# A change to a kernel

A Trainium2 kernel in raw Bass. Each change is traced through the code before it is run; then its result is given, and at the end why.

## The inputs

The reference program's inputs, by name, type and shape:

~~~text
x: float32 [5120, 64]
adj: float32 [5120, 5120]
L0_gnn_W_u: float32 [64, 64]
L0_gnn_diag_u: float32 [2048]
L0_gnn_par_u: float32 [2]
L0_gnn_W_i: float32 [64, 64]
L0_gnn_diag_i: float32 [3072]
L0_gnn_par_i: float32 [2]
L0_gnn_ln_gamma: float32 [64]
L0_gnn_ln_beta: float32 [64]
L1_gnn_t: float32 [1]
L2_gnn_weight: float32 [4, 64, 64]
L2_gnn_bias: float32 [64]
L3_gnn_W: float32 [128, 64]
L3_gnn_b: float32 [64]
~~~

## The kernel

This version passes the check below.

~~~python
from contextlib import ExitStack
import concourse.bass as bass
from concourse import mybir
P = 128
D = 64
BW = 512
Q = BW // P
N = 5120
NB = N // BW
NT = N // P
CH = 2 * Q
NC = NT // CH
NU = 2048
EPS = 1e-5
A_SLOTS = 5
SLOTS = A_SLOTS + NB
ORDER = [8, 9, 6, 7, 4, 5, 2, 3, 0, 1]
T_BANKS = (6, 7)
V_BANK = 5
ACC_BANKS = (5, 4, 3)
P1_BANK = 2
HT_BANK, AUX_BANK = 1, 0
ODD, EVEN, H1 = range(3)
ALU = mybir.AluOpType
F32 = mybir.dt.float32
AX = mybir.AxisListType
def half_rows(m):
    return list(range(NB)) if m % 2 else [0] + list(range(NB - 2, 0, -1)) if m == 4 else list(range(NB - 2, -1, -1))
def half_cols(m, i):
    return list(range(i)) if m % 2 else list(range(1, NB)) if (m, i) == (4, 0) else list(range(NB - 1, i, -1))
def end_order(n):
    if n % 2 == 0:
        return list(range(NB))
    return [0] + list(range(NB - 1, 0, -1)) if n == 5 else list(range(NB - 1, -1, -1))
PANELS = [(m, i) for m in range(5) for i in half_rows(m)]
def ended(n, i):
    return NB * (n - 2) + end_order(n).index(i) + 1
def saved(m, i):
    return (NB - 1) * m + (i if m % 2 else NB - 2 - i) + 1
def l_count(m, i):
    return NB * (m // 2) + i + 1
def plan_blocks():
    use, release, told = [], {}, {}
    n_off = 0
    for m, i in PANELS:
        cols = half_cols(m, i)
        if m % 2:
            cols.insert(len(cols) - 1 if m == 1 and cols else len(cols), i)
        for j in cols:
            use.append((m, i, j))
            if j != i:
                n_off += 1
                release[m, i, j], told[m, i, j] = len(use), ("blk_used", n_off)
        if m % 2 and i:
            release[m, i - 1, i - 1], told[m, i - 1, i - 1] = len(use), ("defer_done", l_count(m, i - 1))
        if (m, i) == (1, NB - 1):
            release[1, i, i], told[1, i, i] = len(use), ("defer_done", l_count(1, i))
        if (m, i) == (4, 0):
            release[3, NB - 1, NB - 1], told[3, NB - 1, NB - 1] = len(use), ("defer_done", l_count(3, NB - 1))
    holds = {s: (0, s, NB - 1) for s in range(NB - 1)}
    free_at = {s: release[holds[s]] for s in holds}
    wait = {s: told[holds[s]] for s in holds}
    free_at[NB - 1], wait[NB - 1] = -1, ("av_step", NC * (NB - 1) + 1)
    for s in range(NB, NB + A_SLOTS):
        free_at[s], wait[s] = -2, ("gathered", 0)
    plan = {b: (s, 0, None) for s, b in holds.items()}
    loads = {s: 0 for s in range(SLOTS)}
    for at, b in enumerate(use):
        if b in plan:
            continue
        s = min(free_at, key=lambda k: free_at[k])
        assert free_at[s] <= at
        loads[s] += 1
        plan[b] = (s, loads[s], wait[s])
        free_at[s], wait[s] = release[b], told[b]
    return use, plan, {b: t[1] for b, t in told.items() if t[0] == "blk_used"}
def graph_layers(nc, x, adj, W_u, diag_u, par_u, W_i, diag_i, par_i, ln_gamma, ln_beta, t, cheb_w, cheb_b,
                 sage_w, sage_b, out):
    with ExitStack() as ctx:
        def sb(name, shape):
            return ctx.enter_context(nc.sbuf_tensor(name, shape, F32))
        def sem(name):
            return ctx.enter_context(nc.semaphore(name))
        turned = nc.dram_tensor("turned", [NB, NB, P, Q * BW], F32).ap()
        pool = sb("pool", [P, SLOTS, Q, BW])
        X = sb("X", [P, NT, D])
        S = sb("S", [P, NT, 3, D])
        part = sb("part", [P, NB, BW])
        yT = sb("yT", [P, 2, BW])
        y1 = sb("y1", [P, 2, BW])
        hT = sb("hT", [D, 2, BW])
        g = sb("g", [P, 2, CH, D])
        tmp = sb("tmp", [P, CH, D])
        tmp2 = sb("tmp2", [P, CH, D])
        st1 = sb("st1", [P, CH])
        st2 = sb("st2", [P, CH])
        vT = yT
        minus_half = sb("minus_half", [P, CH])
        v_rows = part[:, 1, 0:Q * D].rearrange("p (q d) -> p q d", q=Q)
        w_ui = part[0:D, 2, 0:2 * D].rearrange("p (k d) -> p k d", k=2)
        diag_rows = part[0:NT, 3, 0:P]
        wc = part[:, 4, 0:4 * D].rearrange("p (k d) -> p k d", k=4)
        rowsum = sb("rowsum", [P, NT])
        rs_part = sb("rs_part", [P, NB, Q])
        rdeg = sb("rdeg", [P, NT])
        ident = sb("ident", [P, P])
        fold = sb("fold", [P, D])
        pars = sb("pars", [P, 4])
        cpar = sb("cpar", [P, 2])
        cdiag = sb("cdiag", [P, NT])
        gamma8 = sb("gamma8", [P, D])
        beta = sb("beta", [P, D])
        b_cheb = sb("b_cheb", [P, D])
        b_sage = sb("b_sage", [P, D])
        r_end = sb("r_end", [P, 2 * D])
        r_w3 = sb("r_w3", [P, D])
        r_aux = sb("r_aux", [D, D])
        r_sage = sb("r_sage", [P, D])
        r_sage_aux = sb("r_sage_aux", [D, 2, D])
        ps = ctx.enter_context(nc.psum_tensor("ps", [P, 8, BW], F32))
        x_in = [sem(f"x_in{m}") for m in range(NC)]
        small_in = sem("small_in")
        consts_step = sem("consts_step")
        consts = sem("consts")
        zeros = sem("zeros")
        a_in = [sem(f"a_in{s}") for s in range(A_SLOTS)]
        b_out = [sem(f"b_out{s}") for s in range(NB)]
        diag_turned = sem("diag_turned")
        h0_ready = sem("h0_ready")
        h0_turned = sem("h0_turned")
        h0_copied = sem("h0_copied")
        h0_w = sem("h0_w")
        e_ready = sem("e_ready")
        residual = sem("residual")
        acc_zero = sem("acc_zero")
        t_ready = sem("t_ready")
        even_copied = sem("even_copied")
        odd_copied = sem("odd_copied")
        a_summed = sem("a_summed")
        rs_added = sem("rs_added")
        v_done = sem("v_done")
        vt_copied = sem("vt_copied")
        v_turned = sem("v_turned")
        v_ready = sem("v_ready")
        av_step = sem("av_step")
        gt_copied = sem("gt_copied")
        g_turned = sem("g_turned")
        g_ready = sem("g_ready")
        h_ready = sem("h_ready")
        h1_kept = sem("h1_kept")
        blk_in = [sem(f"blk_in{s}") for s in range(SLOTS)]
        blk_used = sem("blk_used")
        acc_done = sem("acc_done")
        defer_done = sem("defer_done")
        part_saved = sem("part_saved")
        p1_done = sem("p1_done")
        y1_ready = sem("y1_ready")
        y1_upper = sem("y1_upper")
        y_ready = sem("y_ready")
        y_upper = sem("y_upper")
        rows_ready = sem("rows_ready")
        rows_read = sem("rows_read")
        op_ready = sem("op_ready")
        ht_done = sem("ht_done")
        ht_copied = sem("ht_copied")
        aux_done = sem("aux_done")
        aux_read = sem("aux_read")
        fin_step = sem("fin_step")
        out_done = sem("out_done")
        dve_step = sem("dve_step")
        root_asked = sem("root_asked")
        root_done = sem("root_done")
        use, plan, used_no = plan_blocks()
        def block(s):
            return pool[:, s, :, :]
        def flat(s):
            return pool[:, s, :, :].rearrange("p q i -> p (q i)")
        def lane(odd):
            return slice(D, 2 * D) if odd else slice(0, D)
        def turned_panel(J, n):
            if isinstance(J, int):
                return turned[J, n]
            return turned.rearrange("a n p f -> (a n p) f")[bass.ds(J * (NB * P) + n * P, P), :]
        def h_chunk(j):
            return NC - j // 2
        block_ctx = ctx.enter_context(nc.Block())
        def store_out(sp, i):
            sp.wait_ge(fin_step, end_order(5).index(i) + 1)
            dst = out[i * BW:(i + 1) * BW, :].rearrange("(q p) d -> p q d", p=P)
            sp.dma_start(dst, X[:, Q * i:Q * i + Q, :]).then_inc(out_done, 16)
        @block_ctx.sync
        def _(sp):
            def load_a(J, k, first, j=0):
                s, n = k % A_SLOTS, ORDER[k]
                rows = adj[n * BW:(n + 1) * BW, 0 if first else BW:]
                src = rows[:, bass.ts(J if first else j, BW)].rearrange("(q p) j -> p q j", p=P)
                if not (first and k < A_SLOTS):
                    sp.wait_ge(t_ready, Q * (NB * J + k - A_SLOTS + 1))
                    sp.wait_ge(a_summed, NB * J + k - A_SLOTS + 1)
                sp.dma_start(block(NB + s), src).then_inc(a_in[s], 16)
            def load_x(m):
                xr = x.rearrange("(t p) d -> p t d", p=P)
                sp.dma_start(X[:, CH * m:CH * m + CH, :], xr[:, CH * m:CH * m + CH, :]).then_inc(x_in[m], 16)
            load_x(NC - 1)
            sp.dma_start(w_ui[:, 0, :], W_u).then_inc(small_in, 16)
            sp.dma_start(w_ui[:, 1, :], W_i).then_inc(small_in, 16)
            sp.dma_start(diag_rows[0:NU // P, :], diag_u.rearrange("(t p) -> t p", p=P)).then_inc(small_in, 16)
            sp.dma_start(diag_rows[NU // P:, :], diag_i.rearrange("(t p) -> t p", p=P)).then_inc(small_in, 16)
            sp.dma_start(pars[:, 0:2], par_u.partition_broadcast(P)).then_inc(small_in, 16)
            sp.dma_start(pars[:, 2:4], par_i.partition_broadcast(P)).then_inc(small_in, 16)
            sp.dma_start(gamma8[:, :], ln_gamma.partition_broadcast(P)).then_inc(small_in, 16)
            sp.dma_start(beta[:, :], ln_beta.partition_broadcast(P)).then_inc(small_in, 16)
            sp.dma_start(b_cheb[:, :], cheb_b.partition_broadcast(P)).then_inc(small_in, 16)
            sp.dma_start(b_sage[:, :], sage_b.partition_broadcast(P)).then_inc(small_in, 16)
            for h in range(2):
                sp.dma_start(wc[lane(h), :, :], cheb_w.rearrange("k i o -> i k o")).then_inc(small_in, 16)
                sp.dma_start(r_sage[lane(h), :], sage_w[D:, :]).then_inc(small_in, 16)
            sp.dma_start(r_sage_aux[:, :, :], sage_w.rearrange("(k i) o -> i k o", k=2)).then_inc(small_in, 16)
            for k in range(NB):
                load_a(0, k, True)
                if k % 2 == 0 and k // 2 + 1 < NC:
                    load_x(NC - 2 - k // 2)
            with sp.Fori(0, NB - 1) as j:
                for k in range(NB):
                    load_a(j + 1, k, False, j)
            for s in range(NB):
                sp.wait_ge(b_out[s], 16 * NB)
            for m, i, j in use:
                s, nth, wait = plan[m, i, j]
                if not nth:
                    continue
                if wait and wait[0] == "gathered":
                    sp.wait_ge(t_ready, Q * NB * NB)
                    sp.wait_ge(a_summed, NB * NB)
                else:
                    sp.wait_ge({"av_step": av_step, "blk_used": blk_used, "defer_done": defer_done}[wait[0]], wait[1])
                sp.dma_start(flat(s), turned[j, i]).then_inc(blk_in[s], 16)
            for i in end_order(5):
                store_out(sp, i)
            sp.wait_ge(out_done, 16 * NB)
        @block_ctx.gpsimd
        def _(pool_eng):
            steps = [0]
            def step(ins):
                steps[0] += 1
                ins.then_inc(consts_step, 1)
                pool_eng.wait_ge(consts_step, steps[0])
            nc.gpsimd.memset(part[:, 0, :], 0.0).then_inc(zeros, 1)
            step(nc.gpsimd.memset(ident[:, :], 0.0))
            step(nc.gpsimd.affine_select(out=ident[:, :], in_=ident[:, :], compare_op=ALU.not_equal, fill=1.0,
                                         base=0, pattern=[[-1, P]], channel_multiplier=1))
            nc.gpsimd.tensor_tensor(fold[:, :], ident[:, 0:D], ident[:, D:P], ALU.add).then_inc(consts, 1)
            pool_eng.wait_ge(consts, 1)
            pool_eng.wait_ge(small_in, 16 * 15)
            step(nc.gpsimd.tensor_tensor(r_end[lane(0), D:], wc[lane(0), 2, :], wc[lane(0), 2, :], ALU.add))
            step(nc.gpsimd.tensor_tensor(r_end[lane(1), D:], wc[lane(1), 1, :], wc[lane(1), 3, :], ALU.subtract))
            step(nc.gpsimd.tensor_tensor(r_w3[lane(1), :], wc[lane(1), 3, :], wc[lane(1), 3, :], ALU.add))
            step(nc.gpsimd.tensor_tensor(r_aux[:, :], wc[lane(0), 0, :], wc[lane(0), 2, :], ALU.subtract))
            step(nc.gpsimd.memset(minus_half[:, :], -0.5))
            nc.gpsimd.tensor_copy(r_end[:, 0:D], fold[:, :]).then_inc(consts, 1)
            for k in range(4 * NC + 2 * NB):
                if k == NC:
                    pool_eng.wait_ge(h0_ready, NC)
                    step(nc.gpsimd.tensor_tensor(X[:, :, :], X[:, :, :], S[:, :, EVEN, :], ALU.add))
                    nc.gpsimd.tensor_tensor(X[:, :, :], X[:, :, :], beta[:, :].unsqueeze(1).to_broadcast([P, NT, D]),
                                            ALU.add).then_inc(residual, 1)
                m2 = st2[:, 0:CH if k < 4 * NC else Q]
                pool_eng.wait_ge(root_asked, k + 1)
                nc.gpsimd.tensor_tensor(m2, m2, minus_half[:, 0:m2.shape[1]], ALU.pow).then_inc(root_done, 1)
        @block_ctx.tensor
        def _(pe):
            mm = nc.tensor.matmul
            def turn_h0(s):
                m = NC - 1 - s
                pe.wait_ge(h0_ready, s + 1)
                for k in range(CH):
                    ins = nc.tensor.transpose(ps[0:D, k // Q, (k % Q) * P:(k % Q + 1) * P],
                                              S[:, CH * m + k, EVEN, :], ident[:, :])
                ins.then_inc(h0_turned, 1)
                pe.wait_ge(h0_copied, s + 1)
                if s:
                    pe.wait_ge(e_ready, s)
                for k in range(CH):
                    ins = mm(ps[:, 2, D * k:D * k + D], hT[:, k // Q, (k % Q) * P:(k % Q + 1) * P],
                             w_ui[:, int(m >= NU // (CH * P)), :], start=True, stop=True)
                ins.then_inc(h0_w, 1)
            def add_v(J, k):
                pe.wait_ge(a_in[k % A_SLOTS], 16 * (2 * J + k // A_SLOTS + 1))
                for q in range(Q):
                    ins = mm(ps[lane(q % 2), V_BANK, :], S[:, Q * ORDER[k] + q, ODD, :], pool[:, NB + k % A_SLOTS, q, :],
                             start=(k == 0 and q < 2), stop=(k == NB - 1 and q >= 2), skip_group_check=True)
                if k == NB - 1:
                    ins.then_inc(v_done, 1)
            def turn_tiles(J, k, g, first):
                for qj in (2 * g, 2 * g + 1):
                    c = Q * k + qj
                    if c >= 2 or not first:
                        pe.wait_ge((even_copied, odd_copied)[c % 2], 2 * NB * J + c // 2)
                    for qi in range(Q):
                        ins = nc.tensor.transpose(ps[:, T_BANKS[c % 2], qi * P:(qi + 1) * P],
                                                  pool[:, NB + k % A_SLOTS, qi, qj * P:(qj + 1) * P], ident[:, :])
                    ins.then_inc(t_ready, 1)
            def turn_v(J):
                pe.wait_ge(even_copied, 2 * NB * J + 2 * NB - 1)
                pe.wait_ge(vt_copied, J + 1)
                for q in range(Q):
                    ins = mm(ps[:, T_BANKS[0], D * q:D * q + D], vT[:, 0, q * P:(q + 1) * P], fold[:, :],
                             start=True, stop=True)
                ins.then_inc(v_turned, 1)
                pe.wait_ge(v_ready, J + 1)
            def add_av(m, q0, q1):
                for q in range(q0, q1):
                    for n in (2 * m, 2 * m + 1):
                        ins = mm(ps[lane(n % 2), m, :], v_rows[:, q, :], pool[:, n, q, :],
                                 start=False, stop=False, skip_group_check=True)
                if q1 == Q:
                    ins.then_inc(av_step, 1)
            def panel(J, first):
                for s in range(NC):
                    m = NC - 1 - s
                    if first:
                        if s == 0:
                            turn_h0(0)
                        pe.wait_ge(e_ready, s + 1)
                    k = 2 * s
                    add_v(J, k)
                    turn_tiles(J, k, 0, first)
                    add_v(J, k + 1)
                    turn_tiles(J, k, 1, first)
                    if s < NC - 1:
                        if not first:
                            add_av(m - 1, 0, Q // 2)
                        turn_tiles(J, k + 1, 0, first)
                        if first:
                            turn_h0(s + 1)
                        else:
                            add_av(m - 1, Q // 2, Q)
                        turn_tiles(J, k + 1, 1, first)
                    else:
                        turn_tiles(J, k + 1, 0, first)
                        if first:
                            pe.wait_ge(zeros, 1)
                            for c in range(NC):
                                for h in range(2):
                                    mm(ps[lane(h), c, :], part[:, 0, 0:D], part[:, 0, :], start=True, stop=False,
                                       skip_group_check=True)
                        turn_v(J)
                        turn_tiles(J, k + 1, 1, first)
                        add_av(NC - 1, 0, Q)
            pe.wait_ge(consts, 1)
            pe.wait_ge(small_in, 16 * 15)
            nc.tensor.transpose(ps[:, 3, 0:NT], diag_rows[:, :], ident[0:NT, 0:NT]).then_inc(diag_turned, 1)
            panel(0, True)
            with pe.Fori(1, NB) as J:
                panel(J, False)
            pe.wait_ge(even_copied, 2 * NB * NB)
            pe.wait_ge(odd_copied, 2 * NB * NB)
            def turn_av(k):
                pe.wait_ge(gt_copied, k + 1)
                if k >= 2:
                    pe.wait_ge(g_ready, k - 1)
                for q in range(Q):
                    ins = nc.tensor.transpose(ps[:, T_BANKS[k % 2], q * P:(q + 1) * P],
                                              yT[:, k % 2, q * P:(q + 1) * P], ident[:, :])
                ins.then_inc(g_turned, 1)
            for k in range(NC):
                if k:
                    add_av(NC - 1 - k, 0, Q)
                    turn_av(k - 1)
            turn_av(NC - 1)
            def wait_block(m, i, j):
                s, nth, _ = plan[m, i, j]
                if nth:
                    pe.wait_ge(blk_in[s], 16 * nth)
                return pool[:, s, :, :]
            def bank_of(m, i):
                return ACC_BANKS[PANELS.index((m, i)) % len(ACC_BANKS)]
            def wait_bank(m, i):
                k = PANELS.index((m, i))
                if k == 0:
                    pe.wait_ge(vt_copied, NB)
                elif k < len(ACC_BANKS):
                    pe.wait_ge(gt_copied, k)
                else:
                    m0, r = PANELS[k - len(ACC_BANKS)]
                    if m0:
                        pe.wait_ge(y_ready, ended(m0 + 1, r))
                    if m0 == 4:
                        pe.wait_ge(y_upper, half_rows(4).index(r) + 1)
                    elif m0 % 2 and r == NB - 1:
                        pe.wait_ge(y_ready, ended(m0 + 2, r))
                    else:
                        pe.wait_ge(part_saved, saved(m0, r))
            def operands(t):
                return S[:, t, ODD:EVEN + 1, :].rearrange("p k d -> p (k d)")
            def off_diagonal(m, i, j, used=True):
                cols = half_cols(m, i)
                start, stop = j == cols[0], j == cols[-1] and m % 2 == 0
                b = wait_block(m, i, j)
                if start:
                    wait_bank(m, i)
                if m == 0:
                    pe.wait_ge(h_ready, h_chunk(j))
                else:
                    pe.wait_ge(op_ready, ended(min(m, 3) + 1, j))
                for q in range(Q):
                    if m == 4:
                        ins = mm(ps[lane(q % 2), bank_of(m, i), :], S[:, Q * j + q, ODD, :], b[:, q, :],
                                 start=start and q < 2, stop=stop and q >= 2, skip_group_check=True)
                    else:
                        ins = mm(ps[:, bank_of(m, i), :], operands(Q * j + q), b[:, q, :],
                                 start=start and q == 0, stop=stop and q == Q - 1, skip_group_check=True)
                if used:
                    ins.then_inc(blk_used, 1)
            def add_p1(i, j):
                b = wait_block(1, i, j)
                if j == 0:
                    pe.wait_ge(y1_ready, i) if i else pe.wait_ge(gt_copied, 3)
                    if i:
                        pe.wait_ge(y1_upper, i)
                pe.wait_ge(h1_kept, h_chunk(j))
                for q in range(Q):
                    ins = mm(ps[lane(q % 2), P1_BANK, :], S[:, Q * j + q, H1, :], b[:, q, :],
                             start=j == 0 and q < 2, stop=j == i and q >= 2, skip_group_check=True)
                if j == i:
                    ins.then_inc(p1_done, 1)
                return ins
            def on_diagonal(m, i):
                if i < NB:
                    b = wait_block(m, i, i)
                    pe.wait_ge(op_ready, ended(m, i)) if m > 1 else pe.wait_ge(h_ready, h_chunk(i))
                    if i == 0:
                        wait_bank(m, i)
                if i > 0:
                    d = wait_block(m, i - 1, i - 1)
                    pe.wait_ge(op_ready, ended(m + 1, i - 1))
                for q in range(Q):
                    if i < NB:
                        ins = mm(ps[lane(1), bank_of(m, i), :], S[:, Q * i + q, EVEN, :], b[:, q, :],
                                 start=(i == 0 and q == 0), stop=(q == Q - 1), skip_group_check=True)
                        if q == Q - 1:
                            ins.then_inc(acc_done, 1)
                    if i > 0:
                        ins = mm(ps[lane(0), bank_of(m, i - 1), :], S[:, Q * (i - 1) + q, ODD, :], d[:, q, :],
                                 start=(i == 1 and q == 0), stop=(q == Q - 1), skip_group_check=True)
                        if q == Q - 1:
                            ins.then_inc(defer_done, 1)
            def end_rows(n, i):
                c = ended(n, i)
                pe.wait_ge(y_ready, c)
                if n == 5 and i < NB - 1:
                    pe.wait_ge(y_upper, half_rows(4).index(i) + 1)
                if c > 2:
                    pe.wait_ge(rows_read, c - 2)
                sl, rhs = {
                    2: (lane(1), r_end[:, :]),
                    3: (lane(0), r_end[:, :]),
                    4: (lane(1), r_w3[:, :]),
                    5: (slice(0, P) if i < NB - 1 else lane(0), r_sage[:, :]),
                }[n]
                w = rhs.shape[1]
                for q in range(Q):
                    ins = mm(ps[:, T_BANKS[c % 2], P * q:P * q + w], yT[sl, c % 2, q * P:(q + 1) * P], rhs[sl, :],
                             start=True, stop=True)
                ins.then_inc(rows_ready, 1)
            def aux_turn(u):
                i = u if u < NB else end_order(5)[u - NB]
                if u:
                    pe.wait_ge(ht_copied, u)
                else:
                    pe.wait_ge(gt_copied, 4)
                pe.wait_ge(h_ready, h_chunk(i)) if u < NB else pe.wait_ge(op_ready, ended(4, i))
                for q in range(Q):
                    ins = nc.tensor.transpose(ps[0:D, HT_BANK, q * P:(q + 1) * P],
                                              S[:, Q * i + q, EVEN if u < NB else ODD, :], ident[:, :])
                ins.then_inc(ht_done, 1)
            def aux_mul(u):
                pe.wait_ge(ht_copied, u + 1)
                pe.wait_ge(aux_read, u) if u else pe.wait_ge(gt_copied, NC)
                if u < NB:
                    pe.wait_ge(y1_ready, u + 1)
                    pe.wait_ge(y1_upper, u + 1)
                for q in range(Q):
                    h, rows_q = hT[:, u % 2, q * P:(q + 1) * P], ps[:, AUX_BANK, P * q:P * (q + 1)]
                    if u < NB:
                        mm(rows_q[:, 0:D], h, r_aux[:, :], start=True, stop=True)
                        ins = mm(rows_q[:, D:], y1[:, u % 2, q * P:(q + 1) * P], fold[:, :], start=True, stop=True)
                    else:
                        ins = mm(rows_q, h, r_sage_aux[:, :, :].rearrange("p k d -> p (k d)"), start=True, stop=True)
                ins.then_inc(aux_done, 1)
            pe.wait_ge(consts, 2)
            for i in half_rows(0):
                for j in half_cols(0, i):
                    off_diagonal(0, i, j)
            def end_p2(i):
                end_rows(2, i)
                aux_turn(i)
                if i:
                    aux_mul(i - 1)
            for i in half_rows(1):
                if i == 1:
                    end_p2(0)
                elif i:
                    off_diagonal(1, i, 0, used=False)
                    end_p2(i - 1)
                for j in range(i):
                    if j == i - 1:
                        add_p1(i, j)
                        add_p1(i, i)
                        off_diagonal(1, i, j)
                    elif j:
                        add_p1(i, j)
                        off_diagonal(1, i, j)
                    else:
                        add_p1(i, 0).then_inc(blk_used, 1)
                if i == 0:
                    add_p1(0, 0)
                on_diagonal(1, i)
            end_p2(NB - 1)
            on_diagonal(1, NB)
            aux_mul(NB - 1)
            end_rows(3, NB - 1)
            for i in half_rows(2):
                for idx, j in enumerate(half_cols(2, i)):
                    off_diagonal(2, i, j)
                    if idx == 0 and i < NB - 2:
                        end_rows(3, i + 1)
            end_rows(3, 0)
            for i in half_rows(3):
                if i == 1:
                    end_rows(4, 0)
                for j in half_cols(3, i):
                    off_diagonal(3, i, j)
                    if j == 0 and i > 1:
                        end_rows(4, i - 1)
                on_diagonal(3, i)
            for k, i in enumerate(half_rows(4)):
                for idx, j in enumerate(half_cols(4, i)):
                    off_diagonal(4, i, j)
                    if idx == 0 and k == 0:
                        end_rows(4, NB - 1)
                        aux_turn(NB)
                    elif idx == 0:
                        if k == 1:
                            end_rows(5, 0)
                            aux_turn(NB + 1)
                        aux_mul(NB + k)
                        end_rows(5, end_order(5)[k])
                        aux_turn(NB + k + 1)
                if k == 0:
                    on_diagonal(3, NB)
                    aux_mul(NB)
            aux_mul(2 * NB - 1)
            end_rows(5, end_order(5)[-1])
        @block_ctx.scalar
        def _(act):
            def copy_h0(s):
                act.wait_ge(h0_turned, s + 1)
                if s:
                    act.wait_ge(h0_w, s)
                nc.scalar.copy(hT[:, :, :], ps[0:D, 0:2, :]).then_inc(h0_copied, 1)
            def panel(J, first):
                for k in range(NB):
                    s, n = k // 2, ORDER[k]
                    if first and k == 0:
                        copy_h0(0)
                    if not first:
                        act.wait_ge(av_step, NC * J - (NC - 1 - s))
                        act.wait_ge(b_out[n], 16 * J)
                    for qj in range(Q):
                        c = Q * k + qj
                        if qj % 2 or first:
                            act.wait_ge(t_ready, Q * NB * J + c + 1)
                            nc.scalar.copy(pool[:, n, qj, :], ps[:, T_BANKS[qj % 2], :]).then_inc(
                                (even_copied, odd_copied)[qj % 2], 1)
                        if first and k % 2 and qj == 1 and s < NC - 1:
                            copy_h0(s + 1)
                        if c == Q * NB - 7:
                            act.wait_ge(v_done, J + 1)
                            nc.scalar.copy(vT[:, 0, :], ps[:, V_BANK, :]).then_inc(vt_copied, 1)
                    act.wait_ge(even_copied, 2 * NB * J + 2 * k + 2)
                    act.wait_ge(odd_copied, 2 * NB * J + 2 * k + 2)
                    act.dma_start(turned_panel(J, n), flat(n)).then_inc(b_out[n], 16)
            panel(0, True)
            with act.Fori(1, NB) as J:
                panel(J, False)
            def copy_gt(k):
                act.wait_ge(av_step, NC * (NB - 1) + k + 1)
                if k >= 2:
                    act.wait_ge(g_turned, k - 1)
                nc.scalar.copy(yT[:, k % 2, :], ps[:, NC - 1 - k, :]).then_inc(gt_copied, 1)
            def copy_g(k):
                act.wait_ge(g_turned, k + 1)
                if k >= 2:
                    act.wait_ge(h_ready, k - 1)
                nc.scalar.copy(g[:, k % 2, :, :].rearrange("p (b q) d -> p b q d", b=2),
                               ps[:, T_BANKS[k % 2], :].rearrange("p (q b d) -> p b q d", q=Q, b=2)).then_inc(g_ready, 1)
            for k in range(NC):
                copy_gt(k)
                if k:
                    copy_g(k - 1)
            copy_g(NC - 1)
            def acc_bank(m, i):
                return ACC_BANKS[PANELS.index((m, i)) % len(ACC_BANKS)]
            def save(m, i):
                if m % 2:
                    act.wait_ge(defer_done, l_count(m, i))
                    if m == 1:
                        act.wait_ge(y1_ready, i + 1)
                    h = lane(0)
                else:
                    act.wait_ge(blk_used, used_no[m, i, i + 1])
                    h = lane(1) if m else slice(0, P)
                nc.scalar.copy(part[h, i, :], ps[h, acc_bank(m, i), :]).then_inc(part_saved, 1)
            def upper_p1(i):
                act.wait_ge(p1_done, i + 1)
                if i >= 2:
                    act.wait_ge(aux_done, i - 1)
                nc.scalar.copy(y1[lane(1), i % 2, :], ps[lane(1), P1_BANK, :]).then_inc(y1_upper, 1)
            def upper_p5(i):
                c = ended(5, i)
                act.wait_ge(rows_ready, c - 2)
                act.wait_ge(blk_used, used_no[4, i, half_cols(4, i)[-1]])
                nc.scalar.copy(yT[lane(1), c % 2, :], ps[lane(1), acc_bank(4, i), :]).then_inc(y_upper, 1)
            def copy_ht(u):
                act.wait_ge(ht_done, u + 1)
                if u >= 2:
                    act.wait_ge(aux_done, u - 1)
                nc.scalar.copy(hT[:, u % 2, :], ps[0:D, HT_BANK, :]).then_inc(ht_copied, 1)
            def keep_h1(k):
                act.wait_ge(h_ready, k + 1)
                c = slice(CH * (NC - 1 - k), CH * (NC - k))
                nc.scalar.copy(S[:, c, H1, :], S[:, c, ODD, :]).then_inc(h1_kept, 1)
            for k, i in enumerate(half_rows(0)):
                if k < NC:
                    keep_h1(k)
                save(0, i)
            for i in half_rows(1):
                if i:
                    copy_ht(i - 1)
                upper_p1(i)
                if i:
                    save(1, i - 1)
            copy_ht(NB - 1)
            for i in half_rows(2):
                save(2, i)
            for i in range(NB - 1):
                save(3, i)
            for k, i in enumerate(end_order(5)):
                copy_ht(NB + k)
                if i < NB - 1:
                    upper_p5(i)
                act.wait_ge(aux_done, NB + k + 1)
                if k >= 2:
                    act.wait_ge(fin_step, k - 1)
                nc.scalar.copy(g[:, k % 2, :, :].rearrange("p t d -> p (t d)"), ps[:, AUX_BANK, :]).then_inc(aux_read, 1)
        @block_ctx.vector
        def _(dve):
            vec = nc.vector
            steps = [0]
            def step(ins):
                steps[0] += 1
                ins.then_inc(dve_step, 1)
                dve.wait_ge(dve_step, steps[0])
            roots = [0]
            def wait_root():
                roots[0] += 1
                dve.wait_ge(root_done, roots[0])
            def cols(stat, t):
                return stat.unsqueeze(2).to_broadcast([P, t, D])
            def rows(vecs, t):
                return vecs.unsqueeze(1).to_broadcast([P, t, D])
            def normalise(src, dst, scale, t):
                a, b, m1, m2 = tmp[:, 0:t, :], tmp2[:, 0:t, :], st1[:, 0:t], st2[:, 0:t]
                step(vec.tensor_reduce(m1, src, AX.X, ALU.add))
                step(vec.scalar_tensor_tensor(out=a, in0=cols(m1, t), scalar=-1.0 / D, in1=src, op0=ALU.mult, op1=ALU.add))
                step(vec.tensor_tensor(b, a, a, ALU.mult))
                step(vec.tensor_reduce(m2, b, AX.X, ALU.add))
                vec.tensor_scalar(m2, m2, D * EPS, None, ALU.add).then_inc(root_asked, 1)
                step(scale(a))
                wait_root()
                return vec.tensor_tensor(dst, a, cols(m2, t), ALU.mult)
            def relu_norm(src, dst, t):
                return normalise(src, dst, lambda a: vec.tensor_scalar(a, a, 8.0, 0.0, ALU.mult, ALU.max), t)
            def make_h0(s):
                m = NC - 1 - s
                c = slice(CH * m, CH * m + CH)
                dve.wait_ge(x_in[m], 16)
                relu_norm(X[:, c, :], S[:, c, EVEN, :], CH).then_inc(h0_ready, 1)
                dve.wait_ge(h0_ready, s + 1)
            def make_e(s):
                m = NC - 1 - s
                c = slice(CH * m, CH * m + CH)
                dve.wait_ge(h0_w, s + 1)
                step(vec.tensor_tensor(tmp[:, :, :], ps[:, 2, :].rearrange("p (t d) -> p t d", t=CH),
                                       cols(cdiag[:, c], CH), ALU.mult))
                vec.tensor_tensor(S[:, c, ODD, :], tmp[:, :, :], S[:, c, EVEN, :], ALU.add).then_inc(e_ready, 1)
                dve.wait_ge(e_ready, s + 1)
            def scale_diag():
                dve.wait_ge(small_in, 16 * 15)
                step(vec.tensor_tensor(cpar[:, :], pars[:, 0:4:2], pars[:, 1:4:2], ALU.mult))
                dve.wait_ge(diag_turned, 1)
                nu = NU // P
                step(vec.tensor_scalar(cdiag[:, 0:nu], ps[:, 3, 0:nu], cpar[:, 0:1], None, ALU.mult))
                step(vec.tensor_scalar(cdiag[:, nu:], ps[:, 3, nu:NT], cpar[:, 1:2], None, ALU.mult))
                step(vec.tensor_scalar(gamma8[:, :], gamma8[:, :], 8.0, None, ALU.mult))
            def panel(J, first):
                if first:
                    make_h0(0)
                    scale_diag()
                    make_e(0)
                    make_h0(1)
                for k in range(NB):
                    s, n = k // 2, ORDER[k]
                    if not first:
                        dve.wait_ge(av_step, NC * J - (NC - 1 - s))
                        dve.wait_ge(b_out[n], 16 * J)
                    for h in range(2):
                        c = Q * k + 2 * h
                        if c == Q * NB - 2:
                            copy_v(J)
                        if not first:
                            dve.wait_ge(t_ready, Q * NB * J + c + 1)
                            vec.tensor_copy(pool[:, n, 2 * h, :], ps[:, T_BANKS[0], :]).then_inc(even_copied, 1)
                        if h == 0:
                            dve.wait_ge(a_in[k % A_SLOTS], 16 * (2 * J + k // A_SLOTS + 1))
                            if not first:
                                dve.wait_ge(rs_added, NB * J - (NB - 1 - k))
                        ins = vec.tensor_reduce(rs_part[:, n, 2 * h:2 * h + 2],
                                                pool[:, NB + k % A_SLOTS, 2 * h:2 * h + 2, :], AX.X, ALU.add)
                    ins.then_inc(a_summed, 1)
                    dve.wait_ge(a_summed, NB * J + k + 1)
                    r = rowsum[:, Q * n:Q * n + Q]
                    vec.tensor_tensor(r, r, rs_part[:, n, :], ALU.add).then_inc(rs_added, 1)
                    if first and k % 2 == 0:
                        if s < NC - 1:
                            make_e(s + 1)
                        if s < NC - 2:
                            make_h0(s + 2)
            def copy_v(J):
                dve.wait_ge(v_turned, J + 1)
                vec.tensor_copy(part[:, 1, 0:Q * D], ps[:, T_BANKS[0], 0:Q * D]).then_inc(v_ready, 1)
            step(vec.memset(rowsum[:, :], 0.0))
            panel(0, True)
            with dve.Fori(1, NB) as J:
                panel(J, False)
            dve.wait_ge(rs_added, NB * NB)
            step(vec.tensor_scalar(rdeg[:, :], rowsum[:, :], 1.0, 1.0, ALU.add, ALU.max))
            step(vec.reciprocal(rdeg[:, :], rdeg[:, :]))
            dve.wait_ge(residual, 1)
            for k in range(NC):
                c = slice(CH * (NC - 1 - k), CH * (NC - k))
                x_c, h1 = X[:, c, :], S[:, c, ODD, :]
                dve.wait_ge(g_ready, k + 1)
                step(normalise(g[:, k % 2, :, :], tmp[:, :, :],
                               lambda a: vec.tensor_tensor(a, a, rows(gamma8[:, :], CH), ALU.mult), CH))
                step(vec.tensor_tensor(x_c, x_c, tmp[:, :, :], ALU.add))
                step(relu_norm(x_c, h1, CH))
                step(vec.scalar_tensor_tensor(out=x_c, in0=h1, scalar=-0.1, in1=x_c, op0=ALU.mult, op1=ALU.add))
                relu_norm(x_c, S[:, c, EVEN, :], CH).then_inc(h_ready, 1)
                dve.wait_ge(h_ready, k + 1)
            def end_p1(i):
                dve.wait_ge(p1_done, i + 1)
                if i >= 2:
                    dve.wait_ge(aux_done, i - 1)
                acc = ps[lane(0), P1_BANK, :]
                if i < NB - 1:
                    dve.wait_ge(part_saved, saved(0, i))
                    vec.tensor_tensor(y1[lane(0), i % 2, :], acc, part[lane(0), i, :], ALU.add).then_inc(y1_ready, 1)
                else:
                    vec.tensor_copy(y1[lane(0), i % 2, :], acc).then_inc(y1_ready, 1)
            def end_sum(n, i):
                c = ended(n, i)
                h = lane(n % 2 == 0)
                m = n - 1
                if n % 2 and i == NB - 1:
                    m -= 1
                    dve.wait_ge(defer_done, l_count(m, i))
                elif n % 2:
                    dve.wait_ge(blk_used, used_no[m, i, half_cols(m, i)[-1]])
                else:
                    dve.wait_ge(acc_done, l_count(m, i))
                if c > 2:
                    dve.wait_ge(rows_ready, c - 2)
                acc = ps[h, ACC_BANKS[PANELS.index((m, i)) % len(ACC_BANKS)], :]
                if i < NB - 1:
                    dve.wait_ge(part_saved, saved(m - 1, i))
                    vec.tensor_tensor(yT[h, c % 2, :], acc, part[h, i, :], ALU.add).then_inc(y_ready, 1)
                else:
                    vec.tensor_copy(yT[h, c % 2, :], acc).then_inc(y_ready, 1)
            def end_layer(n, i):
                c = ended(n, i)
                ti = slice(Q * i, Q * i + Q)
                x_i, odd, even = X[:, ti, :], S[:, ti, ODD, :], S[:, ti, EVEN, :]
                r = ps[:, T_BANKS[c % 2], :].rearrange("p (q k d) -> p q k d", q=Q, k=2)
                r0, r1 = r[:, :, 0, :], r[:, :, 1, :]
                a, b, m1 = tmp[:, 0:Q, :], tmp2[:, 0:Q, :], st1[:, 0:Q]
                dve.wait_ge(rows_ready, c)
                def read(ins):
                    ins.then_inc(rows_read, 1)
                    dve.wait_ge(rows_read, c)
                if n == 2:
                    vec.tensor_copy(odd, r0).then_inc(op_ready, 1)
                    read(vec.tensor_tensor(x_i, x_i, r1, ALU.add))
                elif n == 3:
                    vec.scalar_tensor_tensor(out=even, in0=r0, scalar=2.0, in1=even, op0=ALU.mult,
                                             op1=ALU.subtract).then_inc(op_ready, 1)
                    read(vec.tensor_tensor(x_i, x_i, r1, ALU.add))
                elif n == 4:
                    read(vec.tensor_tensor(x_i, x_i, r0, ALU.add))
                    relu_norm(x_i, odd, Q).then_inc(op_ready, 1)
                else:
                    k = end_order(5).index(i)
                    dve.wait_ge(aux_read, NB + k + 1)
                    gi = g[:, k % 2, :, :].rearrange("p (q k) d -> p q k d", k=2)
                    read(vec.tensor_tensor(a, r0, gi[:, :, 1, :], ALU.add))
                    step(vec.tensor_tensor(a, a, cols(rdeg[:, ti], Q), ALU.mult))
                    step(vec.tensor_tensor(a, a, gi[:, :, 0, :], ALU.add))
                    step(vec.tensor_tensor(a, a, rows(b_sage[:, :], Q), ALU.add))
                    step(vec.tensor_scalar(a, a, 0.0, None, ALU.max))
                    step(vec.tensor_tensor(b, a, a, ALU.mult))
                    step(vec.tensor_reduce(m1, b, AX.X, ALU.add))
                    vec.tensor_scalar(st2[:, 0:Q], m1, 1e-24, None, ALU.max).then_inc(root_asked, 1)
                    wait_root()
                    step(vec.tensor_tensor(a, a, cols(st2[:, 0:Q], Q), ALU.mult))
                    vec.tensor_tensor(x_i, x_i, a, ALU.add).then_inc(fin_step, 1)
                    dve.wait_ge(fin_step, k + 1)
                if n < 5:
                    dve.wait_ge(op_ready, c)
            def add_aux(i):
                ti = slice(Q * i, Q * i + Q)
                x_i, a, m1 = X[:, ti, :], tmp[:, 0:Q, :], st1[:, 0:Q]
                aux = ps[:, AUX_BANK, :].rearrange("p (q k d) -> p q k d", q=Q, k=2)
                dve.wait_ge(aux_done, i + 1)
                step(vec.tensor_tensor(x_i, x_i, aux[:, :, 0, :], ALU.add))
                vec.tensor_tensor(a, aux[:, :, 1, :], S[:, ti, H1, :], ALU.mult).then_inc(aux_read, 1)
                dve.wait_ge(aux_read, i + 1)
                step(vec.tensor_reduce(m1, a, AX.X, ALU.add))
                step(vec.tensor_scalar(m1, m1, -0.01, 1.0, ALU.mult, ALU.add))
                step(vec.tensor_tensor(x_i, x_i, cols(m1, Q), ALU.add))
                step(vec.tensor_tensor(x_i, x_i, rows(b_cheb[:, :], Q), ALU.add))
            dve.wait_ge(h1_kept, NC)
            for i in range(NB):
                end_p1(i)
                end_sum(2, i)
                end_layer(2, i)
                if i:
                    add_aux(i - 1)
            for i in end_order(3):
                end_sum(3, i)
                if i == NB - 1:
                    add_aux(i)
                end_layer(3, i)
            for i in end_order(4):
                end_sum(4, i)
                end_layer(4, i)
            order = end_order(5)
            end_sum(5, order[0])
            for k, i in enumerate(order):
                if k < 5:
                    end_sum(5, order[k + 1])
                end_layer(5, i)
                if 5 <= k < NB - 1:
                    end_sum(5, order[k + 1])
_INS = ["x", "adj", "L0_gnn_W_u", "L0_gnn_diag_u", "L0_gnn_par_u", "L0_gnn_W_i", "L0_gnn_diag_i", "L0_gnn_par_i",
        "L0_gnn_ln_gamma", "L0_gnn_ln_beta", "L1_gnn_t", "L2_gnn_weight", "L2_gnn_bias", "L3_gnn_W", "L3_gnn_b"]
def kernel(**inputs):
    import numpy as _np
    import concourse.bacc as _bacc
    from concourse import mybir as _mybir
    from concourse.bass_utils import run_bass_kernel_spmd as _run
    nc = _bacc.Bacc("TRN2", target_bir_lowering=False, num_devices=1)
    arrays, args = {}, []
    for name in _INS:
        a = _np.ascontiguousarray(inputs[name])
        arrays[f"in_{name}"] = a
        args.append(nc.dram_tensor(f"in_{name}", a.shape, _mybir.dt.from_np(a.dtype), kind="ExternalInput").ap())
    args.append(nc.dram_tensor("out", (N, D), F32, kind="ExternalOutput").ap())
    graph_layers(nc, *args)
    r = _run(nc, [arrays], core_ids=[0])
    return r.results[0]["out"]
~~~

## The check

Each version is built for the chip and then run in the instruction-level simulator with its race detector on. The run must end, and the outputs must be finite and agree with the reference within bounds. A version can fail by a data race, a semaphore race, a deadlock, NaN or inf, wrong values, a read of memory that it has not written, or a refusal by the build. The simulator fills memory that was never written with NaN and refuses most reads of bytes that still belong to an earlier tile.

## Change 1, to the kernel above

~~~diff
--- before.py
+++ after.py
@@ -24,6 +24,7 @@
 ALU = mybir.AluOpType
 F32 = mybir.dt.float32
 AX = mybir.AxisListType
+ACT = mybir.ActivationFunctionType
 def half_rows(m):
     return list(range(NB)) if m % 2 else [0] + list(range(NB - 2, 0, -1)) if m == 4 else list(range(NB - 2, -1, -1))
 def half_cols(m, i):
@@ -559,6 +560,16 @@
                 if s:
                     act.wait_ge(h0_w, s)
                 nc.scalar.copy(hT[:, :, :], ps[0:D, 0:2, :]).then_inc(h0_copied, 1)
+            def sum_row_tile(k, q):
+                if q == 0:
+                    act.wait_ge(a_in[k % A_SLOTS], 16 * (k // A_SLOTS + 1))
+                    if k:
+                        act.wait_ge(a_summed, k)
+                t = Q * ORDER[k] + q
+                ins = nc.scalar.activation(part[:, 5 + q, :], pool[:, NB + k % A_SLOTS, q, :], ACT.Copy,
+                                           accum_out=rowsum[:, t:t + 1])
+                if q == Q - 1:
+                    ins.then_inc(a_summed, 1)
             def panel(J, first):
                 for k in range(NB):
                     s, n = k // 2, ORDER[k]
@@ -573,6 +584,8 @@
                             act.wait_ge(t_ready, Q * NB * J + c + 1)
                             nc.scalar.copy(pool[:, n, qj, :], ps[:, T_BANKS[qj % 2], :]).then_inc(
                                 (even_copied, odd_copied)[qj % 2], 1)
+                        if first:
+                            sum_row_tile(k, qj)
                         if first and k % 2 and qj == 1 and s < NC - 1:
                             copy_h0(s + 1)
                         if c == Q * NB - 7:
@@ -704,47 +717,41 @@
                 step(vec.tensor_scalar(cdiag[:, 0:nu], ps[:, 3, 0:nu], cpar[:, 0:1], None, ALU.mult))
                 step(vec.tensor_scalar(cdiag[:, nu:], ps[:, 3, nu:NT], cpar[:, 1:2], None, ALU.mult))
                 step(vec.tensor_scalar(gamma8[:, :], gamma8[:, :], 8.0, None, ALU.mult))
-            def panel(J, first):
-                if first:
-                    make_h0(0)
-                    scale_diag()
-                    make_e(0)
-                    make_h0(1)
+            def panel(J):
                 for k in range(NB):
                     s, n = k // 2, ORDER[k]
-                    if not first:
-                        dve.wait_ge(av_step, NC * J - (NC - 1 - s))
-                        dve.wait_ge(b_out[n], 16 * J)
+                    dve.wait_ge(av_step, NC * J - (NC - 1 - s))
+                    dve.wait_ge(b_out[n], 16 * J)
                     for h in range(2):
                         c = Q * k + 2 * h
                         if c == Q * NB - 2:
                             copy_v(J)
-                        if not first:
-                            dve.wait_ge(t_ready, Q * NB * J + c + 1)
-                            vec.tensor_copy(pool[:, n, 2 * h, :], ps[:, T_BANKS[0], :]).then_inc(even_copied, 1)
+                        dve.wait_ge(t_ready, Q * NB * J + c + 1)
+                        vec.tensor_copy(pool[:, n, 2 * h, :], ps[:, T_BANKS[0], :]).then_inc(even_copied, 1)
                         if h == 0:
                             dve.wait_ge(a_in[k % A_SLOTS], 16 * (2 * J + k // A_SLOTS + 1))
-                            if not first:
-                                dve.wait_ge(rs_added, NB * J - (NB - 1 - k))
+                            if k:
+                                dve.wait_ge(rs_added, NB * (J - 1) + k)
                         ins = vec.tensor_reduce(rs_part[:, n, 2 * h:2 * h + 2],
                                                 pool[:, NB + k % A_SLOTS, 2 * h:2 * h + 2, :], AX.X, ALU.add)
                     ins.then_inc(a_summed, 1)
                     dve.wait_ge(a_summed, NB * J + k + 1)
                     r = rowsum[:, Q * n:Q * n + Q]
                     vec.tensor_tensor(r, r, rs_part[:, n, :], ALU.add).then_inc(rs_added, 1)
-                    if first and k % 2 == 0:
-                        if s < NC - 1:
-                            make_e(s + 1)
-                        if s < NC - 2:
-                            make_h0(s + 2)
+                dve.wait_ge(rs_added, NB * J)
             def copy_v(J):
                 dve.wait_ge(v_turned, J + 1)
                 vec.tensor_copy(part[:, 1, 0:Q * D], ps[:, T_BANKS[0], 0:Q * D]).then_inc(v_ready, 1)
-            step(vec.memset(rowsum[:, :], 0.0))
-            panel(0, True)
+            make_h0(0)
+            scale_diag()
+            for s in range(NC):
+                make_e(s)
+                if s + 1 < NC:
+                    make_h0(s + 1)
+            copy_v(0)
             with dve.Fori(1, NB) as J:
-                panel(J, False)
-            dve.wait_ge(rs_added, NB * NB)
+                panel(J)
+            dve.wait_ge(rs_added, NB * (NB - 1))
             step(vec.tensor_scalar(rdeg[:, :], rowsum[:, :], 1.0, 1.0, ALU.add, ALU.max))
             step(vec.reciprocal(rdeg[:, :], rdeg[:, :]))
             dve.wait_ge(residual, 1)
~~~

### Trace

1. Hunks in order.
 - An alias `ACT` is added.
 - `sum_row_tile(k, q)` is new on the scalar engine. It reads A slot `NB + k % 5`, writes junk to `part[:, 5 + q, :]`, writes one column of `rowsum`, waits on `a_in` and `a_summed`, and increments `a_summed` once per k.
 - The scalar `panel` calls it after each tile copy of J = 0.
 - The vector `panel` keeps only the loop form. Its first-panel branches go, and the `rs_added` counts drop by NB.
 - The `rowsum` memset goes. `make_h0`, `make_e` and `copy_v(0)` are called straight, and the last wait becomes `NB * (NB - 1)`.

2. Operands. The activation reads SBUF [128, 512] fp32 and writes SBUF [128, 512], with a [128, 1] accumulator output. The Trainium skill, "ScalarE activation tables", says the accumulator output adds the fp32 results along the free dim and works with SBUF operands. Copy is a filler function. `5 + q` covers rows 5 to 8 of a ten-row `part`. Row 0 holds zeros, row 1 `v_rows`, row 2 `w_ui`, row 3 `diag_rows` and row 4 `wc`. Rows 5 to 8 have no other user until `save`, which runs on the same scalar engine much later. The operands are legal and the scratch is free.

3. Is `rowsum` written before it is read, now that the memset is gone? `t = Q * ORDER[k] + q` over k = 0..9 and q = 0..3 names all 40 columns once. The first vector read is `vec.tensor_tensor(r, r, rs_part...)` at J = 1, k = 0, after `dve.wait_ge(a_summed, NB * J + k + 1)`, which is 11. Ten increments come from the scalar engine and one from the vector engine, so 11 needs all of them. The 40 columns have landed by then.

4. Does the scratch have an unordered rewrite? At q = 0 and k > 0, `act.wait_ge(a_summed, k)` waits for the last sum of k - 1. The four sums of one k use four different rows. Closed.

5. Counts of `rs_added`. At J = 1, k = 0 there is no wait, and nothing was added before. At k = 1 the wait is 1. At J = 5, k = 4 it is 44, after 40 + 4 adds. The loop tail waits for NB*J, which covers the missing k = 0 wait of the next trip. The final wait is 90 of 90. All of them agree.

6. Can the first panel deadlock? The vector order is h0(0), e(0), h0(1), e(1), ..., e(4), the same as before with the reductions taken out. The tensor engine's `turn_h0(s + 1)` needs `h0_copied`. The scalar engine issues that copy after tile qj = 1 of an odd k, and after sums q = 0 and 1 of that k. Those sums need `a_in`, which `add_v` has already needed, and `a_summed` ≥ k, which the scalar engine's own earlier sums give. `copy_v(0)` needs `v_turned` ≥ 1, which needs `vt_copied` from k = 8, qj = 1. No cycle closes. The roots keep their order: five from h0, then the gpsimd residual add at k = NC.

7. Does SP reuse of an A slot stay guarded in J = 0? `load_a(0, 5)` waits for `a_summed` ≥ 1, after the scalar engine has summed slot 0. `load_a(0, 9)` waits for 5. Only the scalar engine can have incremented by then, so these waits are exact.

8. The semaphore `a_summed` now has two incrementing engines. Is the vector engine's first increment ordered after the scalar engine's tenth? The vector increment at J = 1, k = 0 follows these waits:
 - `av_step` ≥ 5 - 4 = 1, from the tensor engine's `add_av(4, 0, Q)` at the end of panel 0, which comes after tile 39 is turned;
 - `b_out[8]` ≥ 16, the store issued after k = 0;
 - `t_ready` ≥ 41 and 43;
 - `a_in[0]` ≥ 48, for a load that itself waited for `a_summed` ≥ 6.

9. The chain behind `t_ready` 43. Tile c = 0 of J = 1 waits for `even_copied` ≥ 20, the scalar copy of tile 38. Tile c = 1 waits for `odd_copied` ≥ 20, the scalar copy of tile 39. Tile c = 2 waits for `even_copied` ≥ 21, the vector engine's own copy. `add_v(1, 1)` waits for `a_in[1]`, whose load waited for `a_summed` ≥ 7. On the scalar engine the copy of tile 39 comes before `sum_row_tile(9, 3)`, and only that sum carries the tenth increment. Nothing in the chain waits for the sum. The vector increment and the scalar engine's tenth are therefore unordered.

10. Does any wait depend on which arrives first? The vector wait for 11 needs both and is safe. SP at J = 1, k = 4 runs `sp.wait_ge(a_summed, NB * J + k - A_SLOTS + 1)`, which is 10, and `t_ready` ≥ 40. The value 10 can be ten scalar increments, or nine scalar and one vector. In the second case SP loads slot 4 while `sum_row_tile(9, 3)` still reads slot 4 (9 % 5 = 4). The guard no longer names the reader it protects. By k = 5 the wait is 11, which is exact again. At k = 3 the wait is 9, and the scalar engine itself has waited for 9 before tile 39. Exactly one wait per run is ambiguous.

11. How likely is the bad order in time? After tile 39 is copied, the tensor engine still has tile 1, `add_v(1, 1)` and tile 2 to do, and the vector engine then has a copy and a reduction. The scalar sum costs roughly 0.186 + 0.43 µs plus its pointer or accumulator part. The values would normally come out right. The ordering rests only on speed, and no semaphore carries it.

12. For comparison, `even_copied` also moves from the scalar to the vector engine. There the vector engine's first increment waits for `t_ready` 41, which waits for `even_copied` 20, so that handover is ordered. `aux_read` passes from vector to scalar through `aux_done` in the same way. `a_summed` has no such link.

13. Weighing. Numbers, space, operands and progress hold. The one fault is the handover of `a_summed`: scalar increment 10 and vector increment 11 are unordered, and SP's wait for 10 can be met by either. The slot 4 overwrite would follow from it, but where the scalar engine's tenth increment comes first, as step 11 expects, the unordered increments are met first. The forecast is a semaphore race, with some chance that a detector going only by actual timing lets it through.

Verdict before the run: it fails with a semaphore race (chance of passing: 20 in 100).

### Result

The version failed with a semaphore race.

~~~text
SemaphoreRace: DVE (I-5011) increments semaphore 135:a_summed from 10 to 11 and is not ordered after SP (I-6296)'s wait for it >= 10, which can be met by Activation (I-4367) (incremented it to 10) and also by this update: on hardware the wait may pass after either.
~~~

## Trying a fix

Steps 9 and 10 found this: `a_summed` 10 to 11 is the vector engine's J = 1, k = 0 increment, the wait for 10 is SP's at J = 1, k = 4, and Activation's tenth is `sum_row_tile(9, 3)`. The vector engine must wait for that tenth before its loop.

~~~diff
--- before.py
+++ after.py
@@ -750,4 +750,5 @@
                     make_h0(s + 1)
             copy_v(0)
+            dve.wait_ge(a_summed, NB)
             with dve.Fori(1, NB) as J:
                 panel(J)
~~~

Before the loop only the scalar engine increments `a_summed`, so the new wait for 10 is exact and orders every vector increment after the tenth sum. Placed after `copy_v(0)`, it cannot block `v_ready`, which tiles 38 and 39 need, so no cycle closes. No count changes. What remains is a fault hidden so far, for instance in the accumulator output or the scratch rows; the counts and orders recounted show none. Chance of passing: 88 in 100.

The patched version passed the check.

The run confirms that one wait before the loop orders the vector engine's first increment after the tenth sum, and that no second fault follows in the simulator; the patched version was not run on a chip. It cures the fault and keeps the whole change. It also keeps the vector engine's J = 1 copy of tile 0 and its first reduction from running beside the tenth sum. By the same rule, a wait for 10 directly before the vector engine's first increment would also order it; this was not run.

## Why change 1 failed

A wait for a count allows an increment it did not count if that is ordered after the wait or after the increments counted; the message reports the missing order. Before the change, one engine's program order protected `a_summed`. A chip can be harmed: slot 4 could be overwritten while being summed. The Trainium skill's architecture page says engines synchronise only through semaphores. The bad order needs a late Activation, and was not run.

The trace in hindsight. The forecast was right. Step 9 decided it, by showing that the vector engine's chain stops at the copy of tile 39, and step 10 named the one ambiguous wait.

Step 1 is inexact: "the `rs_added` counts drop by NB" holds for the final wait (100 to 90), but the wait inside the panel drops by 1 for k > 0, for example from 2 to 1 at J = 1, k = 1, and is removed for k = 0. Step 5 then used the right values.

The doubt in steps 11 and 13, whether actual timing would let it through, is settled for this checker: it reports the missing order. The patched version keeps the same activation, scratch rows and `rs_added` waits and passes, which fits steps 2 to 6.

To carry over. When a semaphore gains a second incrementing engine, check for each wait that every increment it does not count is ordered after the wait or after the increments it counts, not merely after an earlier instruction of the engine that makes those.
